# A change to a kernel

A Trainium2 kernel in raw Bass. Each change is traced through the code before it is run; then its result is given, and at the end why.

## The inputs

The reference program's inputs, by name, type and shape:

~~~text
x: float32 [4, 256, 256]
ctx_512: float32 [4, 256, 64]
L0_attn_W_DKV_w: float32 [64, 256]
L0_attn_W_DKV_b: float32 [64]
L0_attn_W_UK_w: float32 [2048, 64]
L0_attn_W_UK_b: float32 [2048]
L0_attn_W_UV_w: float32 [2048, 64]
L0_attn_W_UV_b: float32 [2048]
L0_attn_W_KR_w: float32 [64, 128]
L0_attn_W_KR_b: float32 [64]
L0_attn_W_DQ_w: float32 [192, 256]
L0_attn_W_DQ_b: float32 [192]
L0_attn_W_UQ_w: float32 [2048, 192]
L0_attn_W_UQ_b: float32 [2048]
L0_attn_W_QR_w: float32 [64, 128]
L0_attn_W_QR_b: float32 [64]
L0_attn_W_O_w: float32 [256, 2048]
L0_attn_W_O_b: float32 [256]
L0_xattn_W_k: float32 [64, 64]
L0_xattn_b_k: float32 [64]
L0_xattn_ln_gamma: float32 [256]
L0_xattn_ln_beta: float32 [256]
L0_ffn_w_router: float32 [256]
L0_ffn_wq: float32 [256, 2048]
L0_ffn_bq: float32 [2048]
L0_ffn_wk: float32 [256, 1024]
L0_ffn_bk: float32 [1024]
L0_ffn_wv: float32 [256, 1024]
L0_ffn_bv: float32 [1024]
L0_ffn_wo: float32 [2048, 256]
L0_ffn_w_gate: float32 [256, 1024]
L0_ffn_w_up: float32 [256, 1024]
L0_ffn_w_down: float32 [1024, 256]
L0_ffn_ln1_w: float32 [256]
L0_ffn_ln2_w: float32 [256]
L1_attn_w_qkv: float32 [768, 256]
L1_attn_b_qkv: float32 [768]
L1_attn_w_out: float32 [256, 256]
L1_attn_b_out: float32 [256]
L1_xattn_Wq: float32 [256, 256]
L1_xattn_Wkv_expand: float32 [512, 64]
L1_xattn_Wout: float32 [256, 256]
L1_ffn_gate_weight: float32 [28, 256]
L1_ffn_w_gate: float32 [28, 256, 176]
L1_ffn_w_up: float32 [28, 256, 176]
L1_ffn_w_down: float32 [28, 176, 256]
~~~

## The kernel

This version passes the check below. Parts that the changes do not touch are left out, as marked.

~~~python
from contextlib import ExitStack
import numpy as np
import concourse.bass as bass
from concourse import mybir
F32 = mybir.dt.float32
BF16 = mybir.dt.bfloat16
F32R = mybir.dt.float32r
ALU = mybir.AluOpType
ACT = mybir.ActivationFunctionType
X = mybir.AxisListType.X
NEG = -1.0e30
NCH = 39
class Queue:
# ... lines 14 to 20 left out
    def wait(self, toks):
# ... lines 22 to 25 left out
        for s, v in need.values():
            self.seen[s.name] = v
            self.ops.append(lambda e, s=s, v=v: e.wait_ge(s, v))
    def add(self, fn, toks=(), inc=True):
        self.wait(toks)
# ... lines 31 to 33 left out
        if inc:
            self.n += 1
            self.ops.append(lambda e, fn=fn: fn(e).then_inc(self.sem, 1))
# ... lines 37 to 45 left out
class DmaSem:
# ... lines 47 to 49 left out
    def load(self, q, out, in_, toks=()):
        q.wait(toks)
        self.n += 16
        q.ops.append(lambda e: e.dma_start(out, in_).then_inc(self.sem, 16))
        return (self.sem, self.n)
    def all(self):
        return (self.sem, self.n)
def tt(q, out, a, b, op, w=()):
    return q.add(lambda e: e.tensor_tensor(out, a, b, op), w)
def tsc(q, out, a, s1, s2, op0, op1=None, w=()):
    if op1 is None:
        return q.add(lambda e: e.tensor_scalar(out, a, s1, None, op0), w)
    return q.add(lambda e: e.tensor_scalar(out, a, s1, s2, op0, op1), w)
def stt(q, out, a, s, b, op0, op1, w=()):
    return q.add(lambda e: e.scalar_tensor_tensor(out=out, in0=a, scalar=s, in1=b, op0=op0, op1=op1), w)
def red(q, out, a, op, w=()):
    return q.add(lambda e: e.tensor_reduce(out, a, X, op), w)
def cp(q, out, a, w=()):
    return q.add(lambda e: e.tensor_copy(out, a), w)
def rec(q, out, a, w=()):
    return q.add(lambda e: e.reciprocal(out, a), w)
def act(q, out, a, func, w=(), bias=0.0, scale=1.0, accum=None):
    if accum is not None:
        return q.add(lambda e: e.activation(out, a, func, bias=bias, scale=scale, accum_out=accum), w)
    return q.add(lambda e: e.activation(out, a, func, bias=bias, scale=scale), w)
def acopy(q, out, a, w=()):
    return q.add(lambda e: e.activation(out, a, ACT.Copy), w)
def mm(q, out, l, r, start, stop, w=(), inc=False):
    q.k += l.dtype == F32
    return q.add(lambda e: e.matmul(out, l, r, start=start, stop=stop, skip_group_check=True), w, inc)
def tr(q, out, a, ident, w=(), inc=False):
    return q.add(lambda e: e.transpose(out, a, ident), w, inc)
def program(nc, D, out, debug=None):
    ctx = ExitStack()
    with ctx:
        def sb(name, shape, dt=F32):
            return ctx.enter_context(nc.sbuf_tensor(name, shape, dt))
        def sem(name):
            return ctx.enter_context(nc.semaphore(name))
        PE, V, A, G, SP = [Queue(sem("q_" + n), n == "pool") for n in ("pe", "dve", "act", "pool", "sp")]
        B = [ctx.enter_context(nc.psum_tensor(f"B{i}", [128, 512], F32)) for i in range(8)]
        free = [[] for _ in range(8)]
        x = sb("x", [128, 8, 256])
        xh = sb("xh", [128, 8, 256])
        xT = sb("xT", [128, 2, 1024])
        ctxT = sb("ctxT", [65, 1024])
        ident = sb("ident", [128, 128])
        utri = sb("utri", [128, 128])
        iota1 = sb("iota1", [128, 128])
        identb = sb("identb", [128, 128], BF16)
# ... lines 100 to 106 left out
        R1 = sb("R1", [128, 9248])
        R2 = sb("R2", [128, 13120])
        def view(R, off, *shape, parts=128):
            n = int(np.prod(shape))
            v = R[0:parts, off:off + n]
            if len(shape) == 2:
                v = v.rearrange("p (a b) -> p a b", b=shape[1])
            elif len(shape) == 3:
                v = v.rearrange("p (a b c) -> p a b c", b=shape[1], c=shape[2])
            return v
# ... lines 117 to 125 left out
        def load(group, out_, name, q=None, w=(), src=lambda d: d):
            if group not in dsems:
                dsems[group] = DmaSem(sem("d_" + group))
            return dsems[group].load(q or SP, out_, src(D[name]), w)
        def got(group):
            return dsems[group].all()
        def mark(name):
            MARKS.append((name, {"pe": PE.k, "dve": V.k}))
        def dump(n):
            mark(f"stage {n}")
            if debug:
# ... lines 137 to 139 left out
                t = dsems["dbg"].load(SP, D["dbg"][n], x[:, :, :], toks)
                V.wait([t])
        def barrier():
            toks = [q.now() for q in (PE, V, A, G)]
            for q in (PE, V, A, G, SP):
                q.wait(toks)
# ... lines 146 to 156 left out
        gb = sb("gb", [128, 2, 256])
# ... lines 158 to 173 left out
        load("k", gb[:, :, :], "gb", A)
        load("k", wrb[:, :], "wrb", A)
        load("k", utri[:, :], "utri", A)
        load("k", iota1[:, :], "iota1", A)
# ... lines 178 to 183 stand in the diff
        rope = sb("rope", [128, 2, 128])
        load("f", fgu[:, :, :], "fgu")
        load("f", fwd[:, :, :], "fwd")
        load("f", rope[:, :, :], "rope")
        load("f", bqkv[:, :], "bqkv")
        fg = fgu[:, :, :].rearrange("p a b -> p (a b)")
        w1q = fg[:, 0:1536].rearrange("p (a b) -> p a b", a=2)
        b1q = fg[:, 1536:2304]
        w1o = fg[:, 2304:2816].rearrange("p (a b) -> p a b", a=2)
        b1o = fg[:, 2816:3072]
        xq = sb("xq", [128, 2, 4, 128])
        xk = sb("xk", [64, 4, 128])
        xv = fg[0:64, 3584:3840]
        xo = fg[:, 3072:3584].rearrange("p (a b) -> p a b", a=2)
        gt = sb("gt", [128, 2, 28])
        selm = bqkv[0:84, 0:NCH * 64].bitcast(BF16)
# ... lines 200 to 206 left out
        def ln(t, w, eps=1e-5):
            a = V.add(lambda e: e.bn_stats(st[:, t, :], x[:, t, :]), w)
            a = V.add(lambda e: e.bn_aggr(mv[:, t, :], st[:, t, :]), [a])
            a = tsc(V, rs[:, t:t + 1], mv[:, t, 1:2], eps, None, ALU.add, w=[a])
            a = tt(G, rs[:, t:t + 1], rs[:, t:t + 1], mh[:, 0:1], ALU.pow, [a, t_mh])
            return tsc(V, xh[:, t, :], x[:, t, :], mv[:, t, 0:1], rs[:, t:t + 1], ALU.subtract, ALU.mult, [a])
        def lnx(tiles, w):
            for t in tiles:
                a = V.add(lambda e, t=t: e.bn_stats(st[:, t, :], x[:, t, :]), w)
                a = V.add(lambda e, t=t: e.bn_aggr(mv[:, t, :], st[:, t, :]), [a])
                a = tsc(V, rs[:, t:t + 1], mv[:, t, 1:2], 1e-5, None, ALU.add, w=[a])
                rs_t[t] = tt(G, rs[:, t:t + 1], rs[:, t:t + 1], mh[:, 0:1], ALU.pow, [a, t_mh])
            yield
            for t in tiles:
                xh_t[t] = tsc(V, xh[:, t, :], x[:, t, :], mv[:, t, 0:1], rs[:, t:t + 1], ALU.subtract, ALU.mult, [rs_t[t]])
            yield
        rs_t, xh_t = {}, {}
        def xpose(t, w, bank, eng=None):
# ... lines 225 to 235 left out
        c2 = Carve(R2, 13120)
# ... lines 237 to 252 left out
        O = [c3(2, 128) for _ in range(2)]
# ... lines 254 to 264 left out
        SA = float(128) ** -0.5
# ... lines 266 to 401 left out
        for _ in latents(0, [0, 1, 2, 3, 4, 5]):
# ... lines 403 to 418 left out
        for _ in offsets(0, 3):
# ... lines 420 to 503 left out
        def OP(j):
# ... lines 505 to 512 left out
            if p == 7:
                xv_ = x[:, 2 * b:2 * b + 2, :]
# ... lines 515 to 520 left out
        def tick(n=1):
            for _ in range(n):
                while more and next(more[0], "end") == "end":
                    more.pop(0)
        QP(0)
# ... lines 526 to 541 stand in the diff
                OP(j - 4)
                if (j - 4) % 8 == 7:
                    more.append(x0((j - 4) // 8))
            tick()
# ... lines 546 to 550 left out
        c2 = Carve(R2, 13120)
# ... lines 552 to 588 left out
        a2 = mm(PE, B[2][:, 4:8], ones[:, :], mT[:, 0, :], False, True, (), True)
# ... lines 590 to 603 left out
        free[3], free[4] = [t_x], [t_cs]
# ... lines 605 to 607 left out
        for hf in range(2):
# ... lines 609 to 642 left out
        for i, (eng, h0, nh) in enumerate(((V, 16, 4), (G, 20, 4), (V, 0, 4), (G, 4, 4), (V, 8, 4), (V, 12, 4))):
# ... lines 644 to 656 left out
        qk_t = {}
        for i, h0 in enumerate([16, 20, 0, 4, 8, 12]):
# ... lines 659 to 665 left out
        SF = float(128) ** -0.5
# ... lines 667 to 710 left out
        for hf in range(2):
# ... lines 712 to 721 left out
            th = view(R2, 4096 + hf * 512, 512)
# ... lines 723 to 727 left out
        for nm, dst in (("w1q", w1q), ("b1q", b1q), ("w1o", w1o), ("b1o", b1o), ("xv", xv), ("xo", xo)):
# ... lines 729 to 731 left out
        a2 = tt(V, xs1, xs1, xs, ALU.subtract, [t_h, t_x1])
        a = tt(V, xs1, B[6][:, 0:256], xs1, ALU.add, [a, a2])
        a = tsc(V, xs1, xs1, sm[:, 2:3], None, ALU.mult, w=[a, t_gate])
        for b in range(4):
            bk = (0, 2)[b % 2]
            for c in range(2):
                a2 = mm(PE, B[bk][:, c * 256:c * 256 + 256], SelT[:, 2 * b + c, :], xs1, True, True,
                        [a, t_selT] + free[bk], c == 1)
            xv_ = x[:, 2 * b:2 * b + 2, :]
# ... lines 741 to 746 left out
        def over_r1(name, *shape):
            nonlocal r1_at
            t = nc.alloc_sbuf_tensor_at(name, [128, *shape], F32R, offset=r1_at)
# ... lines 750 to 757 stand in the diff
        ul_ = [over_r1(f"ul{i}", 512) for i in range(2)]
        dh_ = [over_r1(f"dh{i}", 256) for i in range(4)]
        dl_ = [over_r1(f"dl{i}", 256) for i in range(4)]
        c2 = Carve(R2, 13120)
# ... lines 762 to 767 stand in the diff
        Sx = [sT(256) for _ in range(2)]
        oa = [sT(256) for _ in range(2)]
        ms = [c2(16) for _ in range(2)]
        oaT = [c2(2, 128) for _ in range(2)]
# ... lines 772 to 858 stand in the diff
                z_t[b] = zsem[b].load(SP, zin[b % 2], src, [w_t[t - 1], w_t[t]] + ([zt_t[b - 2]] if b >= 2 else []))
        def l1a_out(b):
            for q in range(2):
# ... lines 862 to 870 left out
                op_t[q] = m
                m = tt(V, x[:, t, :], B[1][:, 256:512], x[:, t, :], ALU.add, [m])
                free[1] = [m]
# ... lines 874 to 892 stand in the diff
        kT_ = [c2(4, 256) for _ in range(2)]
# ... lines 894 to 906 stand in the diff
        t_ng = G.add(lambda e: e.tensor_copy(negx3[:, 2, :], negm[:, 0, :]))
        negx = negx3[:, :, :]
        pre = {}
        last_S, last_PV, ox_t, on_t, ot_t = {}, {}, {}, {}, {}
# ... lines 911 to 957 stand in the diff
            mm(PE, B[bk][:, 0:384], identb[:, :], negx, True, False, pre[b] + free[bk] + [t_ng])
            mm(PE, B[bk][:, 0:128], Q[:, 0:128], Kk[:, 0:128], False, True)
            a = mm(PE, B[bk][:, 128:384], Q[:, 128:256], Kk[:, 0:256], False, True, (), True)
            last_S[b] = a
# ... lines 962 to 968 left out
            a = act(A, Px[m][:, 1:3, :].rearrange("p a b -> p (a b)"), B[bk][:, 128:384], ACT.Exp, (),
                    bias=mxx[m][:, 3:4], scale=SX)
            free[bk] = [a]
            xP[i] = a
# ... lines 973 to 1057 stand in the diff
        m8b = [c2(8) for _ in range(2)]
# ... lines 1059 to 1121 stand in the diff
        usp, dsp, g_t, h_t, hrd, hp_t, up_pe = {}, {}, {}, {}, {}, {}, {}
        LAG = 2
        def fetch(n):
            if n < len(steps):
                ring_t[n] = rd[n % NR].load(SP, ring[n % NR], D["wmo"][steps[n][1], :, :], ring_free[n % NR])
# ... lines 1127 to 1133 stand in the diff
                a = acopy(A, dh_[d][:, :], r[:, 512:768], [hrd[n - 4]] if n >= 4 else [])
                b = tt(G, dl_[d][:, :], r[:, 512:768], dh_[d][:, :], ALU.subtract, [a])
                dsp[n] = [a, b]
                ring_free[n % NR] = [b]
                fetch(n + NR)
        def three(out_, lh, ll, rh, rl, start, stop, w, inc=False):
            mm(PE, out_, lh, rh, start, False, w)
            mm(PE, out_, lh, rl, False, False)
            return mm(PE, out_, ll, rh, False, stop, (), inc)
        def moe_up(n):
            hf, c = steps[n]
# ... lines 1145 to 1164 stand in the diff
            free[bk[2]] = [t1]
            m = n % 3
            w = [t1] + ([hrd[n - 3]] if n >= 3 else [])
            a1 = acopy(A, hh_[m][:, :], th, w)
            a2 = tt(G, hl_[m][:, :], th, hh_[m][:, :], ALU.subtract, [a1])
# ... lines 1170 to 1172 left out
        def moe_down(n):
            hf, c = steps[n]
# ... lines 1175 to 1178 left out
            for q in range(4):
                qs = slice(q * 128, q * 128 + 128)
                a = three(B[2 + q // 2][:, (q % 2) * 256:(q % 2) * 256 + 256], hh_[m][:, qs], hl_[m][:, qs],
# ... lines 1182 to 1188 stand in the diff
                    b = tt(V, xv_, B[2 + q][:, :].rearrange("p (q n) -> p q n", q=2), xv_, ALU.add, [a])
                    free[2 + q] = [b]
                    outs.append(dsems["out"].load(SP, D["outv"][:, t0:t0 + 2, :], xv_, [b]))
        def moe(hf):
            n0 = hf * NCH
# ... lines 1194 to 1200 stand in the diff
        dsems["out"] = DmaSem(sem("d_out"))
        for n in range(NR):
            fetch(n)
        def drive(main, side, ratio):
            due = 0.0
            for _ in main:
                due += ratio
                while side is not None and due >= 1.0:
                    due -= 1.0
                    if next(side, "end") == "end":
# ... lines 1211 to 1228 stand in the diff
        if debug:
            SP.wait([dsems["dbg"].all()])
        SP.wait([dsems["out"].all()])
        SP.wait([q.now() for q in (PE, V, A, G)])
# ... lines 1233 to 1269 left out
    hd = lambda w: w.reshape(16, 128, -1).transpose(1, 0, 2)
# ... lines 1271 to 1322 left out
def extra(nc, D, o):
    D["scr"] = nc.dram_tensor("scr", (4, 16, 256, 16), F32).ap()
    D["outv"] = o.rearrange("b (c p) n -> p (b c) n", p=128)
DEBUG = None
def kernel(**inputs):
# ... lines 1328 to 1331 left out
    for name, a in lay(inputs).items():
        arrays[f"in_{name}"] = a
        D[name] = nc.dram_tensor(f"in_{name}", a.shape, mybir.dt.from_np(a.dtype), kind="ExternalInput").ap()
    o = nc.dram_tensor("out_0", (4, 256, 256), F32, kind="ExternalOutput").ap()
    extra(nc, D, o)
    if DEBUG:
        D["dbg"] = nc.dram_tensor("dbg", (5, 128, 8, 256), F32, kind="ExternalOutput").ap()
# ... lines 1339 to 1343 left out
~~~

## The check

Each version is built for the chip and then run in the instruction-level simulator with its race detector on. The run must end, and the outputs must be finite and agree with the reference within bounds. A version can fail by a data race, a semaphore race, a deadlock, NaN or inf, wrong values, a read of memory that it has not written, or a refusal by the build. The simulator fills memory that was never written with NaN and refuses most reads of bytes that still belong to an earlier tile.

## Change 1, to the kernel above

~~~diff
--- before.py
+++ after.py
@@ -178,6 +178,7 @@
         load("kb", identb[:, :], "identb", A)
         load("kb", negm[:, :, :], "negm", A)
         bqkv = sb("bqkv", [128, 4096])
+        fwo_base = (nc.sbuf_base + 31) // 32 * 32
         fwo = sb("fwo", [128, 16, 256])
         fgu = sb("fgu", [128, 2, 2048])
         fwd = sb("fwd", [128, 8, 256])
@@ -526,16 +527,13 @@
         for j in range(NP + 4):
             if j < NP:
                 S(j)
-            tick()
             if 1 <= j <= NP:
                 T(j - 1)
-            tick()
             if j + 1 < NP:
                 QP(j + 1)
             tick()
             if 2 <= j <= NP + 1:
                 PV(j - 2)
-            tick()
             if 3 <= j <= NP + 2:
                 OTr(j - 3)
             if 4 <= j:
@@ -750,8 +748,10 @@
             r1_at += 4 * int(np.prod(shape))
             assert r1_at <= r1_base + 4 * 9248
             return t
-        xTh = over_r1("xTh", 2, 512)
-        xTl = over_r1("xTl", 2, 512)
+        xTh = [over_r1("xTh", 2, 512)]
+        xTl = [over_r1("xTl", 2, 512)]
+        xTh.append(nc.alloc_sbuf_tensor_at("xTh1", [128, 2, 512], F32R, offset=fwo_base))
+        xTl.append(nc.alloc_sbuf_tensor_at("xTl1", [128, 2, 512], F32R, offset=fwo_base + 4096))
         hh_ = [over_r1(f"hh{i}", 512) for i in range(3)]
         hl_ = [over_r1(f"hl{i}", 512) for i in range(3)]
         uh_ = [over_r1(f"uh{i}", 512) for i in range(2)]
@@ -762,6 +762,7 @@
         fwo_ = fwo[:, :, :].rearrange("p a b -> p (a b)")
         fwd_ = fwd[:, :, :].rearrange("p a b -> p (a b)")
         pr = fwo_
+        pr2 = view(R1, 2048, 4096)
         bq = Carve(bqkv, 4096, 2496)
         q1 = [bq(768) for _ in range(2)]
         sT = Carve(SelT[:, :, :].rearrange("p a b -> p (a b)"), 1024)
@@ -772,87 +773,53 @@
         zin = [c2(2, 256) for _ in range(2)]
         wsem = [DmaSem(sem(f"d_scrw{t}")) for t in range(8)]
         zsem = [DmaSem(sem(f"d_scrr{b}")) for b in range(4)]
-        w_t, z_t, zt_t, op_t, oT_t, l1_t, prr = {}, {}, {}, {}, {}, {}, {}
+        w_t, z_t, zt_t, op_t, oT_t, l1_t, prr, prr2, qk_t, m2_t = {}, {}, {}, {}, {}, {}, {}, {}, {}, {}
         V.wait([got("m")])
-        def l1a_proj(t):
-            a = ln(t, [])
-            a = xpose(t, [a], 0)
-            s = t % 2
+        def l1a_mm(t):
             xs_ = [xT[:, k, t * 128:t * 128 + 128] for k in range(2)]
             for k in range(2):
-                b = mm(PE, B[0][:, :], xs_[k], w1q[:, k, 0:512], k == 0, k == 1, [a, got("m")] + free[0], k == 1)
-            w = [l1_t[t - 2]] if t - 2 in l1_t else []
-            free[0] = [tt(V, q1[s][:, 0:512], B[0][:, :], b1q[:, 0:512], ALU.add, [b] + w)]
+                a = mm(PE, B[1][:, :], xs_[k], w1q[:, k, 0:512], k == 0, k == 1, [xt_t[t], got("m")] + free[1], k == 1)
             for k in range(2):
-                b = mm(PE, B[1][:, 0:256], xs_[k], w1q[:, k, 512:768], k == 0, k == 1, free[1], k == 1)
-            b = tt(V, q1[s][:, 512:768], B[1][:, 0:256], b1q[:, 512:768], ALU.add, [b])
-            free[1] = [b]
-            return b
-        def l1a_attn(t, pool, ready):
+                b = mm(PE, B[7][:, 0:256], xs_[k], w1q[:, k, 512:768], k == 0, k == 1, free[7], k == 1)
+            qk_t[t] = (a, b)
+        def l1a_add(t):
+            a, b = qk_t[t]
             s = t % 2
-            q3 = q1[s][:, 0:256].rearrange("p (h o d) -> p h o d", o=1, d=16)
-            k3 = q1[s][:, 256:512].rearrange("p (o g d) -> p o g d", o=1, d=16).to_broadcast([128, 4, 16, 16])
-            sh = [128, 4, 16, 16]
-            reds = []
-            engs = [G, V, G, V] if pool else [V] * 4
-            mt = []
-            for i in range(4):
-                pv4 = pr[:, i * 1024:(i + 1) * 1024].rearrange("p (h g d) -> p h g d", g=16, d=16)
-                mt.append(tt(engs[i], pv4, q3[:, 4 * i:4 * i + 4].to_broadcast(sh), k3, ALU.mult, [ready] + prr.get(i, [])))
-                if not pool:
-                    yield
-            for i in ((1, 3, 0, 2) if pool else range(4)):
-                pv4 = pr[:, i * 1024:(i + 1) * 1024].rearrange("p (h g d) -> p h g d", g=16, d=16)
-                Sv = Sx[s][:, i * 64:i * 64 + 64].rearrange("p (h g) -> p h g", g=16)
-                a = red(V, Sv, pv4, ALU.add, [mt[i]])
-                prr[i] = [a]
-                yield
+            w = m2_t.get(t - 2, [])
+            c = tt(V, q1[s][:, 0:512], B[1][:, :], b1q[:, 0:512], ALU.add, [a] + w)
+            free[1] = [c]
+            c = tt(V, q1[s][:, 512:768], B[7][:, 0:256], b1q[:, 512:768], ALU.add, [b])
+            free[7] = [c]
+            qk_t[t] = c
+        SH = [128, 4, 16, 16]
+        def m1(eng, t, i):
+            q3 = q1[t % 2][:, 0:256].rearrange("p (h o d) -> p h o d", o=1, d=16)
+            k3 = q1[t % 2][:, 256:512].rearrange("p (o g d) -> p o g d", o=1, d=16).to_broadcast(SH)
+            pv4 = pr[:, i * 1024:(i + 1) * 1024].rearrange("p (h g d) -> p h g d", g=16, d=16)
+            m1_t[i] = tt(eng, pv4, q3[:, 4 * i:4 * i + 4].to_broadcast(SH), k3, ALU.mult, [qk_t[t]] + prr.get(i, []))
+        m1_t = {}
+        def r1(t, i):
+            pv4 = pr[:, i * 1024:(i + 1) * 1024].rearrange("p (h g d) -> p h g d", g=16, d=16)
+            Sv = Sx[t % 2][:, i * 64:i * 64 + 64].rearrange("p (h g) -> p h g", g=16)
+            a = red(V, Sv, pv4, ALU.add, [m1_t[i]] + m2_t.get(t - 2, []))
+            prr[i] = [a]
+            return a
+        def smax1(t, a):
+            s = t % 2
             Sv = Sx[s].rearrange("p (h g) -> p h g", g=16)
             a = red(V, ms[s], Sv, ALU.max, [a])
-            msb = ms[s].rearrange("p (h o) -> p h o", o=1).to_broadcast([128, 16, 16])
-            a = tt(V, Sv, Sv, msb, ALU.subtract, [a])
-            a = act(A, Sx[s], Sx[s], ACT.Exp, [a], scale=1.0 / 16.0)
-            yield
+            a = tt(V, Sv, Sv, ms[s].rearrange("p (h o) -> p h o", o=1).to_broadcast([128, 16, 16]), ALU.subtract, [a])
+            return act(A, Sx[s], Sx[s], ACT.Exp, [a], scale=1.0 / 16.0)
+        def smax2(t, a):
+            s = t % 2
+            Sv = Sx[s].rearrange("p (h g) -> p h g", g=16)
             a = red(V, ms[s], Sv, ALU.add, [a])
             a = rec(V, ms[s], ms[s], [a])
-            a = tt(V, Sv, Sv, msb, ALU.mult, [a])
-            yield
-            tP = a
-            mt = []
-            if pool:
-                for i in range(4):
-                    Pg = Sx[s].rearrange("p (h g o) -> p g h o", g=16, o=1)[:, 4 * i:4 * i + 4].to_broadcast(sh)
-                    vg = q1[s][:, 512 + 64 * i:512 + 64 * i + 64].rearrange("p (g o d) -> p g o d", o=1, d=16).to_broadcast(sh)
-                    pv4 = pr[:, i * 1024:(i + 1) * 1024].rearrange("p (g h d) -> p g h d", h=16, d=16)
-                    mt.append(tt(engs[i], pv4, Pg, vg, ALU.mult, [tP] + prr[i]))
-                n = 0
-                for i in (1, 0, 3, 2):
-                    for g in range(4):
-                        a = mm(PE, B[0][:, 0:256], ident[:, :], pr[:, i * 1024 + g * 256:i * 1024 + g * 256 + 256],
-                               n == 0, n == 15, [mt[i]] + free[0], g == 3)
-                        n += 1
-                    prr[i] = [a]
-                a = acopy(A, oa[s], B[0][:, 0:256], [a] + ([oT_t[t - 2]] if t - 2 in oT_t else []))
-                free[0] = [a]
-                l1_t[t] = a
-                yield
-            else:
-                for i in range(4):
-                    P4 = Sx[s][:, i * 64:i * 64 + 64].rearrange("p (h o g) -> p h o g", o=1, g=16).to_broadcast(sh)
-                    vd = q1[s][:, 512:768].rearrange("p (o g d) -> p o d g", o=1, d=16).to_broadcast(sh)
-                    pv4 = pr[:, i * 1024:(i + 1) * 1024].rearrange("p (h d g) -> p h d g", g=16, d=16)
-                    mt.append(tt(V, pv4, P4, vd, ALU.mult, [tP] + prr[i]))
-                    yield
-                for i in range(4):
-                    pv4 = pr[:, i * 1024:(i + 1) * 1024].rearrange("p (h d g) -> p h d g", g=16, d=16)
-                    a = red(V, oa[s][:, i * 64:i * 64 + 64].rearrange("p (h d) -> p h d", d=16), pv4, ALU.add,
-                            [mt[i]] + ([oT_t[t - 2]] if t - 2 in oT_t else []))
-                    prr[i] = [a]
-                    yield
-                l1_t[t] = a
+            return tt(V, Sv, Sv, ms[s].rearrange("p (h o) -> p h o", o=1).to_broadcast([128, 16, 16]), ALU.mult, [a])
+        def to_scr(t, a):
             b, c = divmod(t, 2)
             dst = D["scr"][b, :, c * 128:c * 128 + 128, :].rearrange("h n d -> n h d")
-            w_t[t] = wsem[t].load(SP, dst, oa[s].rearrange("p (h d) -> p h d", d=16), [a])
+            w_t[t] = wsem[t].load(SP, dst, oa[t % 2].rearrange("p (h d) -> p h d", d=16), [a])
             oT_t[t] = w_t[t]
             if c == 1:
                 src = D["scr"][b].rearrange("(q h) (m l) d -> (h m) q (l d)", q=2, l=16)
@@ -874,19 +841,106 @@
                 x3_t[t] = tt(V, x[:, t, :], x[:, t, :], b1o, ALU.add, [m])
                 yield
         x3_t = {}
-        def l1a(tiles, pool):
-            ready = l1a_proj(tiles[0])
+        def l1a_three(tiles):
+            def m2(eng, t, i):
+                Pg = Sx[t % 2].rearrange("p (h g o) -> p g h o", g=16, o=1)[:, 4 * i:4 * i + 4].to_broadcast(SH)
+                vg = q1[t % 2][:, 512 + 64 * i:576 + 64 * i].rearrange("p (g o d) -> p g o d", o=1, d=16).to_broadcast(SH)
+                pv4 = pr2[:, i * 1024:(i + 1) * 1024].rearrange("p (g h d) -> p g h d", h=16, d=16)
+                return tt(eng, pv4, Pg, vg, ALU.mult, [p_t[t]] + prr2.get(i, []))
+            def sums(t, ii):
+                for i in ii:
+                    for g in range(4):
+                        a = mm(PE, B[0][:, 0:256], ident[:, :], pr2[:, i * 1024 + g * 256:i * 1024 + g * 256 + 256],
+                               i == 1 and g == 0, i == 2 and g == 3, [mt[t][i]] + free[0], g == 3)
+                    prr2[i] = [a]
+                if ii[-1] == 2:
+                    a = acopy(A, oa[t % 2], B[0][:, 0:256], [a] + ([oT_t[t - 2]] if t - 2 in oT_t else []))
+                    free[0] = [a]
+                    l1_t[t] = a
+                    to_scr(t, a)
+            p_t, mt = {}, {}
+            l1a_mm(tiles[0])
+            l1a_add(tiles[0])
+            yield
+            for i, e in ((0, G), (1, V), (2, G), (3, V)):
+                m1(e, tiles[0], i)
             yield
             for t in tiles:
-                nxt = ready
-                if t + 1 in tiles:
-                    nxt = l1a_proj(t + 1)
+                nx = t + 1 in tiles
+                r1(t, 1)
+                if nx:
+                    l1a_mm(t + 1)
+                yield
+                r1(t, 3)
+                if t - 1 in mt:
+                    sums(t - 1, (1, 3))
+                yield
+                if nx:
+                    l1a_add(t + 1)
+                r1(t, 0)
+                yield
+                a = r1(t, 2)
+                yield
+                a = smax1(t, a)
+                yield
+                if t - 1 in mt:
+                    sums(t - 1, (0, 2))
+                if nx:
+                    m1(G, t + 1, 0)
+                    m1(V, t + 1, 1)
                     yield
-                yield from l1a_attn(t, pool, ready)
-                ready = nxt
+                    m1(G, t + 1, 2)
+                    m1(V, t + 1, 3)
+                    yield
+                p_t[t] = smax2(t, a)
+                yield
+                mt[t] = {}
+                for i, j in ((1, 0), (3, 2)):
+                    mt[t][i] = m2(V, t, i)
+                    mt[t][j] = m2(G, t, j)
+                    yield
+                m2_t[t] = list(mt[t].values())
                 if t % 2 == 0 and t != tiles[0]:
                     yield from l1a_out(t // 2 - 1)
-            for _ in range(3):
+            t = tiles[-1]
+            sums(t, (1, 3))
+            yield
+            sums(t, (0, 2))
+            for _ in range(5):
+                yield
+            yield from l1a_out(t // 2)
+        def l1a_one(tiles):
+            l1a_mm(tiles[0])
+            l1a_add(tiles[0])
+            yield
+            for t in tiles:
+                s = t % 2
+                if t + 1 in tiles:
+                    l1a_mm(t + 1)
+                for i in range(4):
+                    m1(V, t, i)
+                    yield
+                    a = r1(t, i)
+                    yield
+                a = smax1(t, a)
+                if t + 1 in tiles:
+                    l1a_add(t + 1)
+                yield
+                tP = smax2(t, a)
+                yield
+                for i in range(4):
+                    P4 = Sx[s][:, i * 64:i * 64 + 64].rearrange("p (h o g) -> p h o g", o=1, g=16).to_broadcast(SH)
+                    vd = q1[s][:, 512:768].rearrange("p (o g d) -> p o d g", o=1, d=16).to_broadcast(SH)
+                    pv4 = pr[:, i * 1024:(i + 1) * 1024].rearrange("p (h d g) -> p h d g", g=16, d=16)
+                    a = tt(V, pv4, P4, vd, ALU.mult, [tP] + prr[i])
+                    yield
+                    a = red(V, oa[s][:, i * 64:i * 64 + 64].rearrange("p (h d) -> p h d", d=16), pv4, ALU.add,
+                            [a] + ([oT_t[t - 2]] if t - 2 in oT_t else []))
+                    prr[i] = [a]
+                    yield
+                m2_t[t] = [a]
+                to_scr(t, a)
+            for _ in range(6):
                 yield
             yield from l1a_out(tiles[-1] // 2)
         qT_ = [c2(4, 256) for _ in range(2)]
@@ -894,13 +948,13 @@
         va = [c2(2, 16, 17) for _ in range(2)]
         Px = [c2(3, 128) for _ in range(4)]
         PTx = [c2(3, 128) for _ in range(4)]
-        OxT = c2(4, 256)
+        OxT = [c2(4, 256), view(fwd_, 1024, 4, 256)]
         Ox = view(fwd_, 0, 2, 256)
         OTx = view(fwd_, 512, 2, 256)
         mxx = [c2(4) for _ in range(4)]
         rcx = c2(2, 16)
         t_v1 = [G.add(lambda e, s=s: e.memset(va[s][:, :, :, 16:17], 1.0)) for s in range(2)][-1]
-        t_ox = G.add(lambda e: e.memset(OxT, 0.0))
+        t_ox = [G.add(lambda e, i=i: e.memset(OxT[i], 0.0)) for i in range(2)][-1]
         negx3 = sb("negx3", [128, 3, 128], BF16)
         G.add(lambda e: e.memset(negx3[:, 1, :], 0.0))
         G.add(lambda e: e.tensor_copy(negx3[:, 0, :], negm[:, 0, :]), [got("kb")])
@@ -911,47 +965,68 @@
         xP, xT_t, xPT, xPV = {}, {}, {}, {}
         SX = 0.25
         x4_t = {}
-        def l1x_pre(b):
+        def xbank(b):
+            return (2, 3, 4, 5, 6) if b < 2 else (0, 0, 1, 7, 1)
+        def l1x_kv(b):
             s = b % 2
-            for t in (2 * b, 2 * b + 1):
-                a = ln(t, [x3_t[t]])
-                a = xpose(t, [a], 6, V)
+            bk = xbank(b)[4]
             bs = slice(b * 256, b * 256 + 256)
             w = [last_S[b - 2]] if b >= 2 else []
             toks = []
-            yield
+            for g in range(2):
+                for cc in range(2):
+                    m = mm(PE, B[bk][:, cc * 256:cc * 256 + 256], xk[:, 2 * g + cc, :], ctxT[0:64, bs], True, True,
+                           [got("l")] + free[bk], cc == 1)
+                m = acopy(A, kT_[s][:, 2 * g:2 * g + 2, :], B[bk][:, :].rearrange("p (c n) -> p c n", c=2), [m] + w)
+                free[bk] = [m]
+                toks.append(m)
+                yield
+            w = [last_PV[b - 2]] if b >= 2 else []
+            for c in range(2):
+                m = mm(PE, B[bk][:, c * 256:c * 256 + 256], ctxT[0:64, (2 * b + c) * 128:(2 * b + c) * 128 + 128], xv,
+                       True, True, [got("m")] + free[bk], c == 1)
+            for c in range(2):
+                m2 = acopy(A, va[s][:, c, :, 0:16], B[bk][:, c * 256:c * 256 + 256].rearrange("p (h d) -> p h d", d=16),
+                           [m, t_v1] + w)
+            free[bk] = [m2]
+            pre[b] = toks + [m2]
+            yield
+        def xpair(b, bk, dsts):
+            for i, t in enumerate((2 * b, 2 * b + 1)):
+                for c in range(2):
+                    a = tr(PE, B[bk][:, (2 * c + i) * 128:(2 * c + i) * 128 + 128], xh[:, t, c * 128:(c + 1) * 128],
+                           ident[:, :], [xh_t[t]] + free[bk], i == 1 and c == 1)
+            src = B[bk][:, :].rearrange("p (c n) -> p c n", c=2)
+            r = dsts(src, a)
+            free[bk] = r
+            return r
+        def l1x_pre(b):
+            s = b % 2
+            bk = xbank(b)[4]
+            bs = slice(b * 256, b * 256 + 256)
+            yield from lnx((2 * b, 2 * b + 1), [x3_t[2 * b], x3_t[2 * b + 1]])
+            a = xpair(b, bk, lambda src, a: [acopy(A, xT[:, :, bs], src, [a])])
+            yield
+            w = [last_S[b - 2]] if b >= 2 else []
             for g in range(2):
                 for cc in range(2):
                     c = 2 * g + cc
                     for k in range(2):
-                        m = mm(PE, B[7][:, cc * 256:cc * 256 + 256], xq[:, k, c, :], xT[:, k, bs],
-                               k == 0, k == 1, [a, got("l")] + free[7], k == 1 and cc == 1)
-                m = acopy(A, qT_[s][:, 2 * g:2 * g + 2, :], B[7][:, :].rearrange("p (c n) -> p c n", c=2), [m] + w)
-                free[7] = [m]
-                toks.append(m)
-                yield
-                for cc in range(2):
-                    m = mm(PE, B[6][:, cc * 256:cc * 256 + 256], xk[:, 2 * g + cc, :], ctxT[0:64, bs], True, True,
-                           free[6], cc == 1)
-                m = cp(V, kT_[s][:, 2 * g:2 * g + 2, :], B[6][:, :].rearrange("p (c n) -> p c n", c=2), [m] + w)
-                free[6] = [m]
-                toks.append(m)
-                yield
-            w = [last_PV[b - 2]] if b >= 2 else []
-            for c in range(2):
-                m = mm(PE, B[7][:, c * 256:c * 256 + 256], ctxT[0:64, (2 * b + c) * 128:(2 * b + c) * 128 + 128], xv,
-                       True, True, free[7], c == 1)
-            for c in range(2):
-                m2 = acopy(A, va[s][:, c, :, 0:16], B[7][:, c * 256:c * 256 + 256].rearrange("p (h d) -> p h d", d=16),
-                           [m, t_v1] + w)
-            free[7] = [m2]
-            pre[b] = toks + [m2]
-            yield
+                        m = mm(PE, B[bk][:, cc * 256:cc * 256 + 256], xq[:, k, c, :], xT[:, k, bs],
+                               k == 0, k == 1, a + [got("l")] + free[bk], k == 1 and cc == 1)
+                m = acopy(A, qT_[s][:, 2 * g:2 * g + 2, :], B[bk][:, :].rearrange("p (c n) -> p c n", c=2), [m] + w)
+                free[bk] = [m]
+                pre[b].append(m)
+                if g == 0:
+                    yield
+            preq[b] = True
+            yield
+        preq = {}
         def xs_step(b, h):
             i = b * 16 + h
             s = b % 2
             c, j = divmod(h, 4)
-            bk = 2 + i % 2
+            bk = xbank(b)[i % 2]
             r = slice(32 * j, 32 * j + 32)
             Q = qT_[s][r, c, :]
             Kk = kT_[s][r, c, :]
@@ -973,85 +1048,97 @@
         def xt_step(b, h):
             i = b * 16 + h
             m = i % 4
+            bk = xbank(b)[2]
             for c in range(3):
-                a = tr(PE, B[4][:, c * 128:c * 128 + 128], Px[m][:, c, :], ident[:, :], [xP[i]] + free[4], c == 2)
+                a = tr(PE, B[bk][:, c * 128:c * 128 + 128], Px[m][:, c, :], ident[:, :], [xP[i]] + free[bk], c == 2)
             xT_t[i] = a
             w = [a] + ([xPV[i - 4]] if i >= 4 else [])
-            a = acopy(A, PTx[m], B[4][:, 0:384].rearrange("p (c n) -> p c n", c=3), w)
-            free[4] = [a]
+            a = acopy(A, PTx[m], B[bk][:, 0:384].rearrange("p (c n) -> p c n", c=3), w)
+            free[bk] = [a]
             xPT[i] = a
         def xpv_step(b, h):
             i = b * 16 + h
             s = b % 2
             m = i % 4
             c, j = divmod(h, 4)
-            o = B[5][32 * j:32 * j + 17, 0:256]
-            mm(PE, o, va[s][:, 0, h, :], PTx[m][:, 0:2, :], True, False, [xPT[i]] + free[5])
+            bk = xbank(b)[3]
+            o = B[bk][32 * j:32 * j + 17, 0:256]
+            mm(PE, o, va[s][:, 0, h, :], PTx[m][:, 0:2, :], True, False, [xPT[i]] + free[bk])
             a = mm(PE, o[:, 128:256], va[s][:, 1, h, :], PTx[m][:, 2, :], False, True, (), True)
             xPV[i] = a
             last_PV[b] = a
             for_rows = slice(32 * j, 32 * j + 17)
-            a = cp(V, OxT[for_rows, c, :], o, [a, t_ox] + ([ox_t[b - 1]] if b - 1 in ox_t else []))
-            free[5] = [a]
+            a = cp(V, OxT[s][for_rows, c, :], o, [a, t_ox] + ([ox_t[b - 2]] if b >= 2 else []))
+            free[bk] = [a]
             ot_t[b] = a
         def x_end(b):
+            bk = xbank(b)[4]
             for qc in range(2):
                 for c in range(4):
-                    m = tr(PE, B[6][:, c * 128:c * 128 + 128], OxT[:, c, qc * 128:qc * 128 + 128], ident[:, :],
-                           [ot_t[b]] + free[6], c == 3)
+                    m = tr(PE, B[bk][:, c * 128:c * 128 + 128], OxT[b % 2][:, c, qc * 128:qc * 128 + 128], ident[:, :],
+                           [ot_t[b]] + free[bk], c == 3)
                 if qc == 1:
                     ox_t[b] = m
-                src = B[6][:, :].rearrange("p (h d) -> p h d", d=32)
+                src = B[bk][:, :].rearrange("p (h d) -> p h d", d=32)
                 a = rec(V, rcx[:, qc, :], src[:, :, 16], [m])
                 a = tt(V, Ox[:, qc, :].rearrange("p (h d) -> p h d", d=16), src[:, :, 0:16],
                        rcx[:, qc, :].rearrange("p (h o) -> p h o", o=1).to_broadcast([128, 16, 16]), ALU.mult,
                        [a] + ([on_t[b - 1]] if b - 1 in on_t else []))
-                free[6] = [a]
-            yield
+                free[bk] = [a]
+                yield
             for c in range(2):
                 for qc in range(2):
-                    m = tr(PE, B[6][:, c * 256 + qc * 128:c * 256 + qc * 128 + 128], Ox[:, qc, c * 128:c * 128 + 128],
-                           ident[:, :], [a] + free[6], c == 1 and qc == 1)
+                    m = tr(PE, B[bk][:, c * 256 + qc * 128:c * 256 + qc * 128 + 128], Ox[:, qc, c * 128:c * 128 + 128],
+                           ident[:, :], [a] + free[bk], c == 1 and qc == 1)
             on_t[b] = m
-            m = acopy(A, OTx, B[6][:, :].rearrange("p (c n) -> p c n", c=2), [m] + ([x4_pe[b - 1]] if b - 1 in x4_pe else []))
-            free[6] = [m]
+            m = acopy(A, OTx, B[bk][:, :].rearrange("p (c n) -> p c n", c=2), [m] + ([x4_pe[b - 1]] if b - 1 in x4_pe else []))
+            free[bk] = [m]
+            yield
             for qc in range(2):
                 for k in range(2):
-                    a = mm(PE, B[7][:, qc * 256:qc * 256 + 256], OTx[:, k, qc * 128:qc * 128 + 128], xo[:, k, :],
-                           k == 0, k == 1, [m] + free[7], k == 1 and qc == 1)
+                    a = mm(PE, B[bk][:, qc * 256:qc * 256 + 256], OTx[:, k, qc * 128:qc * 128 + 128], xo[:, k, :],
+                           k == 0, k == 1, [m] + free[bk], k == 1 and qc == 1)
             x4_pe[b] = a
             xv_ = x[:, 2 * b:2 * b + 2, :]
-            a = tt(V, xv_, B[7][:, :].rearrange("p (q n) -> p q n", q=2), xv_, ALU.add, [a])
-            free[7] = [a]
+            a = tt(V, xv_, B[bk][:, :].rearrange("p (q n) -> p q n", q=2), xv_, ALU.add, [a])
+            free[bk] = [a]
             x4_t[b] = a
             yield
         x4_pe = {}
-        def l1x(b0, first_pre=True):
-            if first_pre:
-                yield from l1x_pre(b0)
-            late = []
+        def l1x(b0):
             heads = [(b, h) for b in (b0, b0 + 1) for h in range(16)]
-            extra_ = []
+            extra_ = [l1x_kv(b0), l1x_kv(b0 + 1)]
+            def extra():
+                if extra_ and next(extra_[0], "end") == "end":
+                    extra_.pop(0)
+            asked = []
             for i in range(len(heads) + 4):
                 if i < len(heads):
+                    b = heads[i][0]
+                    while b not in preq:
+                        if b not in asked and 2 * b + 1 in x3_t:
+                            asked.append(b)
+                            extra_.append(l1x_pre(b))
+                        extra()
+                        yield
                     xs_step(*heads[i])
-                    if i == 6:
+                    if i >= 4 and b0 + 1 not in asked and 2 * b0 + 3 in x3_t:
+                        asked.append(b0 + 1)
                         extra_.append(l1x_pre(b0 + 1))
                 if 2 <= i <= len(heads) + 1:
                     xt_step(*heads[i - 2])
                 if i >= 4:
                     xpv_step(*heads[i - 4])
-                    if heads[i - 4][1] == 15:
-                        b = heads[i - 4][0]
+                    b, hd = heads[i - 4]
+                    if hd == 15:
                         extra_.append(x_end(b))
-                        if b == b0:
-                            extra_.append(router(2 * b, 2 * b + 1))
-                if extra_ and next(extra_[0], "end") == "end":
-                    extra_.pop(0)
-                yield
+                        extra_.append(router(b))
+                yield
+                if extra_:
+                    extra()
+                    yield
             for g in extra_:
                 yield from g
-            yield from router(2 * b0 + 2, 2 * b0 + 3)
         xTm = xT
         p30 = [c2(30) for _ in range(2)]
         r30 = [c2(30) for _ in range(2)]
@@ -1059,63 +1146,66 @@
         rr = [c2(4) for _ in range(2)]
         cwr = [c2(28) for _ in range(2)]
         cwp = [sb(f"cwp{i}", [128, 3, 28], BF16) for i in range(2)]
-        cwT = fg[0:84, 3840:4096].bitcast(BF16)
+        cwT = [fg[0:84, 3840:4096].bitcast(BF16), fwo_[0:84, 2048:2304].bitcast(BF16)]
         for i in range(2):
             G.add(lambda e, i=i: e.memset(p30[i][:, 28:29], 2.0))
             t_pad = G.add(lambda e, i=i: e.memset(p30[i][:, 29:30], 3.0))
         cw_t, cwc_t, xs_t = {}, {}, {}
-        moe_last = []
-        def router(*tiles):
-            for t in tiles:
-                s = t % 2
-                bk = 6 + s
-                hs = slice((t % 4) * 128, (t % 4) * 128 + 128)
-                a = ln(t, [x4_t[t // 2]])
-                for c in range(2):
-                    a2 = tr(PE, B[bk][:, c * 128:c * 128 + 128], xh[:, t, c * 128:c * 128 + 128], ident[:, :],
-                            [a] + free[bk], c == 1)
-                src = B[bk][:, 0:256].rearrange("p (c n) -> p c n", c=2)
-                f = acopy(A, xT[:, :, t * 128:t * 128 + 128], src, [a2])
-                h_ = acopy(A, xTh[:, :, hs], src, moe_last)
-                l_ = tt(V, xTl[:, :, hs], src, xTh[:, :, hs], ALU.subtract, [h_])
-                free[bk] = [h_, l_]
-                xs_t[t] = l_
-                yield
+        def router(b):
+            tl = (2 * b, 2 * b + 1)
+            hf, c0 = divmod(b, 2)
+            bk = xbank(b)[4]
+            hs = slice(c0 * 256, c0 * 256 + 256)
+            yield from lnx(tl, [x4_t[b]])
+            def parts(src, a):
+                f = acopy(A, xT[:, :, b * 256:b * 256 + 256], src, [a])
+                h_ = acopy(A, xTh[hf][:, :, hs], src)
+                return [tt(V, xTl[hf][:, :, hs], src, xTh[hf][:, :, hs], ALU.subtract, [h_])]
+            xs_t[b] = xpair(b, bk, parts)
+            yield
+            a = xs_t[b]
+            for s, t in enumerate(tl):
                 for k in range(2):
-                    a = mm(PE, B[bk][:, 256:284], xT[:, k, t * 128:t * 128 + 128], gt[:, k, :], k == 0, k == 1,
-                           [f, l_] + free[bk], k == 1)
-                lg = B[bk][:, 256:284]
-                a = V.add(lambda e, s=s, lg=lg: e.tensor_reduce(rr[s][:, 0:1], lg, X, ALU.max, negate=True), [a])
-                a = act(A, p30[s][:, 0:28], lg, ACT.Exp, [a, t_pad], bias=rr[s][:, 0:1], accum=rr[s][:, 1:2])
-                free[bk] = [a]
-                yield
-                a = rec(V, rr[s][:, 2:3], rr[s][:, 1:2], [a])
-                a = tsc(V, p30[s][:, 0:28], p30[s][:, 0:28], rr[s][:, 2:3], None, ALU.mult, w=[a])
-                a = V.add(lambda e, s=s: e.max(m8b[s], p30[s]), [a])
-                a = V.add(lambda e, s=s: e.match_replace(r30[s], m8b[s], p30[s], 0.0), [a])
-                a = tt(V, r30[s][:, 0:28], p30[s][:, 0:28], r30[s][:, 0:28], ALU.subtract, [a])
-                a = red(V, rr[s][:, 3:4], r30[s][:, 0:28], ALU.add, [a])
-                a = tsc(V, rr[s][:, 3:4], rr[s][:, 3:4], 1e-20, None, ALU.add, w=[a])
-                a = rec(V, rr[s][:, 3:4], rr[s][:, 3:4], [a])
-                a = tsc(V, cwr[s], r30[s][:, 0:28], rr[s][:, 3:4], None, ALU.mult, w=[a])
-                w = [cw_t[t - 2]] if t >= 2 else []
-                a = cp(V, cwp[s][:, 0, :], cwr[s], [a] + w)
-                a = tt(V, cwr[s], cwr[s], cwp[s][:, 0, :], ALU.subtract, [a])
-                a = cp(V, cwp[s][:, 1, :], cwr[s], [a])
-                a = tt(V, cwr[s], cwr[s], cwp[s][:, 1, :], ALU.subtract, [a])
-                a = cp(V, cwp[s][:, 2, :], cwr[s], [a])
-                yield
-                pb = B[bk][:, :].bitcast(BF16)
-                a = tr(PE, pb[0:84, 0:128], cwp[s][:, :, :].rearrange("p a b -> p (a b)"), identb[:, :],
-                       [a] + free[bk], True)
-                cw_t[t] = a
-                a = cp(V, cwT[:, hs], pb[0:84, 0:128], [a] + moe_last)
-                free[bk] = [a]
-                cwc_t[t] = a
-                yield
+                    m = mm(PE, B[bk][:, s * 32:s * 32 + 28], xT[:, k, t * 128:t * 128 + 128], gt[:, k, :], k == 0, k == 1,
+                           a + free[bk], k == 1)
+            for s, t in enumerate(tl):
+                lg = B[bk][:, s * 32:s * 32 + 28]
+                m = V.add(lambda e, s=s, lg=lg: e.tensor_reduce(rr[s][:, 0:1], lg, X, ALU.max, negate=True), [m])
+            for s, t in enumerate(tl):
+                lg = B[bk][:, s * 32:s * 32 + 28]
+                a = act(A, p30[s][:, 0:28], lg, ACT.Exp, [m, t_pad], bias=rr[s][:, 0:1], accum=rr[s][:, 1:2])
+            free[bk] = [a]
+            yield
+            tk = [[a], [a]]
+            for f in (lambda s, w: rec(V, rr[s][:, 2:3], rr[s][:, 1:2], w),
+                      lambda s, w: tsc(V, p30[s][:, 0:28], p30[s][:, 0:28], rr[s][:, 2:3], None, ALU.mult, w=w),
+                      lambda s, w: V.add(lambda e: e.max(m8b[s], p30[s]), w),
+                      lambda s, w: V.add(lambda e: e.match_replace(r30[s], m8b[s], p30[s], 0.0), w),
+                      lambda s, w: tt(V, r30[s][:, 0:28], p30[s][:, 0:28], r30[s][:, 0:28], ALU.subtract, w),
+                      lambda s, w: red(V, rr[s][:, 3:4], r30[s][:, 0:28], ALU.add, w),
+                      lambda s, w: tsc(V, rr[s][:, 3:4], rr[s][:, 3:4], 1e-20, None, ALU.add, w=w),
+                      lambda s, w: rec(V, rr[s][:, 3:4], rr[s][:, 3:4], w),
+                      lambda s, w: tsc(V, cwr[s], r30[s][:, 0:28], rr[s][:, 3:4], None, ALU.mult, w=w),
+                      lambda s, w: cp(V, cwp[s][:, 0, :], cwr[s], w + ([cw_t[b - 1]] if b else [])),
+                      lambda s, w: tt(V, cwr[s], cwr[s], cwp[s][:, 0, :], ALU.subtract, w),
+                      lambda s, w: cp(V, cwp[s][:, 1, :], cwr[s], w),
+                      lambda s, w: tt(V, cwr[s], cwr[s], cwp[s][:, 1, :], ALU.subtract, w),
+                      lambda s, w: cp(V, cwp[s][:, 2, :], cwr[s], w)):
+                for s in range(2):
+                    tk[s] = [f(s, tk[s])]
+            yield
+            pb = B[bk][:, :].bitcast(BF16)
+            for s in range(2):
+                a = tr(PE, pb[0:84, s * 128:s * 128 + 128], cwp[s][:, :, :].rearrange("p a b -> p (a b)"), identb[:, :],
+                       tk[s] + free[bk], True)
+            cw_t[b] = a
+            a = cp(V, cwT[hf][:, hs], pb[0:84, 0:256], [a])
+            free[bk] = [a]
+            cwc_t[b] = a
+            yield
         NR = 2
         ring = [c2(768) for _ in range(NR)]
-        thb = [view(fwd_, 1024 + 512 * i, 512) for i in range(2)]
+        thb = [gb[:, :, :].rearrange('p a b -> p (a b)'), sb('thb', [128, 512])[:, :]]
         rd = [DmaSem(sem(f"ring{i}")) for i in range(NR)]
         steps = [(hf, c) for hf in range(2) for c in range(NCH)]
         ring_t, ring_free = {}, [[] for _ in range(NR)]
@@ -1127,7 +1217,7 @@
         def wsplit(n):
             if n < len(steps):
                 s, r, d = n % 2, ring[n % NR], n % 4
-                w = [ring_t[n]] + ([up_pe[n - 2]] if n >= 2 else [])
+                w = [ring_t[n]] + ([up_pe[n - 2]] if n >= 2 else [l1_t[5]])
                 a = acopy(A, uh_[s][:, :], r[:, 0:512], w)
                 b = tt(G, ul_[s][:, :], r[:, 0:512], uh_[s][:, :], ALU.subtract, [a])
                 usp[n] = [a, b]
@@ -1145,20 +1235,21 @@
             s = n % 2
             Wh = uh_[s][:, :].rearrange("p (j m) -> p j m", m=128)
             Wl = ul_[s][:, :].rearrange("p (j m) -> p j m", m=128)
-            bk = [4 + (3 * n + i) % 4 for i in range(3)]
+            bk = [4, 5, 6]
             for u in range(2):
                 for k in range(2):
-                    a = three(B[bk[u]][:, :], Wh[:, 2 * k + u, :], Wl[:, 2 * k + u, :], xTh[:, k, :], xTl[:, k, :],
-                              k == 0, k == 1, usp[n] + [xs_t[4 * hf + q] for q in range(4)] + free[bk[u]], k == 1)
+                    a = three(B[bk[u]][:, :], Wh[:, 2 * k + u, :], Wl[:, 2 * k + u, :], xTh[hf][:, k, :], xTl[hf][:, k, :],
+                              k == 0, k == 1, usp[n] + xs_t[2 * hf] + xs_t[2 * hf + 1] + free[bk[u]], k == 1)
                 if u == 0:
                     g_ = a
+                    t1 = act(A, thb[s], B[4][:, :], ACT.Silu, [g_] + ([hp_t[n - 2]] if n >= 2 else []))
+                    free[bk[0]] = [t1]
+                    yield
             up_pe[n] = a
-            a = mm(PE, B[bk[2]][:, :], selm[:, c * 128:c * 128 + 128], cwT, True, True,
-                   [cwc_t[4 * hf + q] for q in range(4)] + [got("lb")] + free[bk[2]], True)
+            a = mm(PE, B[bk[2]][:, :], selm[:, c * 128:c * 128 + 128], cwT[hf], True, True,
+                   [cwc_t[2 * hf], cwc_t[2 * hf + 1]] + [got("lb")] + free[bk[2]], True)
             gp, up, cb = [B[i][:, :] for i in bk]
             th = thb[s]
-            t1 = act(A, th, gp, ACT.Silu, [g_] + ([hp_t[n - 2]] if n >= 2 else []))
-            free[bk[0]] = [t1]
             t1 = tt(V, th, up, th, ALU.mult, [t1, a])
             free[bk[1]] = [t1]
             t1 = tt(V, th, cb, th, ALU.mult, [t1])
@@ -1182,7 +1273,6 @@
                           dh_[n % 4][:, :], dl_[n % 4][:, :], False, c == NCH - 1, h_t[n] + dsp[n], q == 3)
             hrd[n] = a
             if c == NCH - 1:
-                moe_last[:] = [a]
                 for q in range(2):
                     t0 = 4 * hf + 2 * q
                     xv_ = x[:, t0:t0 + 2, :]
@@ -1194,7 +1284,8 @@
             for c in range(NCH + LAG):
                 if c < NCH:
                     wsplit(n0 + c + 1)
-                    moe_up(n0 + c)
+                    yield from moe_up(n0 + c)
+                    yield
                 if c >= LAG:
                     moe_down(n0 + c - LAG)
                 yield
@@ -1211,18 +1302,29 @@
                         side = None
             return side
         mark("L1 start")
-        for _ in l1a(range(0, 4), True):
+        for tl in ((0, 1), (2, 3, 4, 5, 6, 7)):
+            for _ in lnx(tl, []):
+                pass
+        xt_t = {}
+        for t in range(8):
+            xt_t[t] = xpose(t, [xh_t[t]], 2 + t % 4)
+        xt_t = {t: xt_t[7] for t in range(8)}
+        side = l1a_three(range(0, 6))
+        while 1 not in x3_t:
+            next(side)
+        mark("L1A b0")
+        side = drive(l1x(0), side, 0.8)
+        for _ in side or ():
             pass
-        mark("L1A h0")
-        side = l1a(range(4, 8), False)
-        side = drive(l1x(0), side, 1.0)
         wsplit(0)
         mark("L1X h0")
-        side = drive(moe(0), side, 2.0)
+        def second():
+            yield from l1a_one(range(6, 8))
+            yield from l1x(2)
+        side = drive(moe(0), second(), 1.2)
+        mark("MoE h0")
         for _ in side or ():
             pass
-        mark("MoE h0")
-        drive(l1x(2), None, 0)
         mark("L1X h1")
         drive(moe(1), None, 0)
         mark("end")
~~~

### Trace

1. Hunks in order.
- `fwo_base`: the aligned SBUF address taken just before `fwo`.
- Layer-0 loop: three `tick()` calls removed, one kept.
- `xTh`, `xTl` become lists; the second pair is allocated under new names `xTh1`, `xTl1` at `fwo_base` and `fwo_base + 4096`, F32R.
- `pr2 = view(R1, 2048, 4096)`.
- `l1a_mm`/`l1a_add` (B1, B7), `m1`, `r1`, `smax1/2`, `to_scr`.
- `l1a_three` (sums in B0 from `pr2`), `l1a_one`.
- `OxT` doubled, second at `fwd_` 1024:2048; `t_ox` memsets both.
- `xbank`: (2,3,4,5,6) for b<2, (0,0,1,7,1) otherwise; `l1x_kv`, `xpair`, `l1x_pre`, `x_end`, `l1x`.
- `cwT[1]` at `fwo_` 2048:2304; `router` per pair; `moe_last` removed.
- `thb` moved to `gb` and a new tensor; `wsplit` waits on `l1_t[5]` for n<2.
- `moe_up`: banks 4,5,6, now a generator; new driver.

2. Byte map of R1, assuming `r1_at` starts at `r1_base`, in floats: `xTh[0]` 0:1024, `xTl[0]` 1024:2048, `hh_` 2048:3584, `hl_` 3584:5120, `uh_` 5120:6144, `ul_` 6144:7168, `dh_`, `dl_` to 9216. `pr2` is 2048:6144, under the name R1, over `hh_`, `hl_`, `uh_`. Are the first writers of those ordered after the last `pr2` reader? `wsplit(0)` and `wsplit(1)` wait on `l1_t[5]`, the `acopy` after the last `sums` matmul. `hh_` is written after `t1`, which follows matmuls waiting on `usp[n]`. `hl_` follows `a1`. `[l1_t[5]]` closes it.

3. Byte map of `fwo`: `pr` is floats 0:4096. `xTh1` covers 0:1024, `xTl1` 1024:2048, `cwT[1]` 2048:2304. Last `pr` user is `l1a_one` on tile 7. `router(2)` writes `xTh[1]` on A after `xh_t[4]`, which V produces later than those reductions and after waits on V tokens; `second()` issues `l1x(2)` only after `l1a_one` has ended. The chain `xpair` transposes, then `acopy`, orders it. Each F32R tensor is written under its own name before `three` reads it: `hs` 0:256 by b=2, 256:512 by b=3. `cwT[1]` likewise is written under `fwo` before the `selm` matmul.

4. `l1a_three`, by hand. Prologue: `l1a_mm(0)`, `l1a_add(0)`, four `m1`. Trip t=0: `r1(0,1)` reads `m1_t[1]` of tile 0; `l1a_add(1)` writes `q1[1]`. `m1(G,1,0)` waits on `qk_t[1]` and `prr[0]`. Trip t=1: `l1a_add(2)` overwrites `q1[0]` and waits on `m2_t[0]`, all four `m2` tokens, G's included. `r1(t,·)` overwriting `Sx[s]` waits on `m2_t[t-2]`. `m2(·,t,i)` waits on `prr2[i]` of tile t-1, set by `sums(t-1)` earlier in the trip. Accumulation in B0: `start` at i=1,g=0, the first issued, stop at i=2,g=3; 16 matmuls. No transposes into B0 are printed between the halves for b<2. Tile 5: final `sums` sets `l1_t[5]`, `w_t[5]`. `l1a_out(0)` at t=2 needs `z_t[0]`, set by `sums(1,(0,2))` in the same trip. Consistent; most of `l1a_out` is left out.

5. `t_ox`: two G memsets, readers wait on the second only. Program order on GpSimd does not order different cores, but each core finishes its share of the first memset before it starts the second, and the second completes only when all eight cores are done. Is `fwd_` 1024:2048 free then? Its layer-0 reads lie before lines left out; possible hazard, not shown.

6. Banks in `l1x(0)` beside `l1a_three`: side uses B0, B1, B7; main uses 2 to 6. The initial `xpose` uses 2 to 5 through `free`. Disjoint.

7. Banks in `moe(0)` beside `second()`: MoE uses B4, B5, B6 and accumulates in B2, B3; `second()` uses B0, B1, B7. In `l1x(2)`, B1 serves both `xt_step` and the extras (`l1x_kv`, `xpair`, `x_end`, `router`). Does an extra yield while holding B1 with an unread result? `l1x_kv`: copy issued, `free[bk]` set before each yield. `l1x_pre`, `x_end`: each segment ends with its reader and `free[bk]`. `router`: `xpair` sets `free[bk]` to the V subtract, which waits on `h_`. Each segment is self-contained.

8. PSUM readers in `parts`: `f` and `h_` on A, then `tt(V, xTl…, src, …, [h_])`. V reads the bank after A's second read completes. `h_ = acopy(A, xTh…, src)` has no wait but follows `f`, which waited on the transposes, on the same queue. Gate matmuls read `xT` written by `f` and wait on V's token, which follows `h_`; A's semaphore counts `f` as the earlier increment, so count of `h_` implies both. Closed by `[h_]`.

9. Router softmax: both reduces on V, `m` is the second; the acts wait on `m`, so V is off the bank. The V count covers `rr[0]`. `tk = [[a],[a]]` uses the second act. The first reduce waits on the last matmul (s=1,k=1). Two groups share the bank at columns 0:28 and 32:60, the first complete before the second `start`; the Trainium skill, "PSUM — Partial Sum Buffer", states that `first_mm` clears bits, not data, so the first logits survive.

10. `xs_step` for b≥2 uses B0 on every head, waiting on `free[0]`, the last Exp. Lines 962 to 968, with the V max, are left out; the Exp takes its bias from `mxx`. No overlap shown.

11. `moe_up`: Silu on B4 writes `thb[s]` after `hp_t[n-2]`. B5 for step n waits on `free[5]`, V's first multiply of n-1; B6 on `free[6]`. V's `t1` waits on `[t1, a]`, the `selm` matmul, later on PE than the B5 group. Matmuls complete in order per the Trainium skill, "TensorE: Matmul & The Clock Gate". First Silu write to `gb`: its last reader is in layer 0, behind V and PE chains.

12. Removed waits. `moe_last` guarded `xTh`, `cwT`; halves now have separate buffers. Old `xpose(t,[a],6,V)` rewriting `xT`: the new A copy to `xT[:, :, bs]` follows `x3_t`, downstream of `l1a_mm` of those tiles. `OxT[s]` waits on `ox_t[b-2]`; for b=2,3 these exist after `l1x(0)` drains its extras. `on_t[b-1]`, `x4_pe[b-1]`, `cw_t[b-1]` exist because extras run one after another. `l1x_kv` dropped nothing: `got("l")`, `got("m")` added.

13. Generator logic. `l1x(0)` appends `l1x_pre(1)` only once `x3_t[3]` exists, set at t=4 by the side, which advances 0.8 per yield. `pre[b]` is set by `l1x_kv` before `l1x_pre` appends, by queue order. `l1x(2)` needs `x3_t[5]`, `x3_t[7]`: from `l1a_out(2)`, drained before `wsplit(0)`, and `l1a_out(3)`. `zt_t[b-2]` for b=2,3 is set in left-out lines. `lnx((2..7))` at start fills `xh_t`; later `lnx` rewrites `xh` after `x3_t`, downstream of the transposes through `xt_t[7]`. `xt_t[7]` standing for all eight depends on `xpose`'s engine choice, left out. The tick removal only delays `more`; its drain is left out.

14. Space: new `thb` 2048 bytes plus 1024 floats in `c2` unchanged; the total cannot be formed.

15. No certain fault shows in the printed lines. The riskiest new access is `pr2` under `uh_`/`hh_`, closed by `[l1_t[5]]`; next are the orderings of steps 5 and 13, which rest on left-out lines and would appear as a race. The forecast is a pass.

Verdict before the run: it passes the check (chance of passing: 57 in 100).

### Result

The version passed the check.

## Why change 1 passed

A near version failed with a data race:

~~~text
PsumBankConflict: PSUM bank conflict (core 0): Activation READ(B6) and the earlier DVE READ(B6) both use PSUM bank 6, partitions 0-31, and nothing orders them: the earlier instruction is DVE instruction #843 and engine Activation is only synchronized with DVE instructions through #842.
Prior Instruction I-6653 : DVE TensorReduce out=[dt.float32@R2_set+11036:[[13120, 128], [1, 1]]] in=[dt.float32@B6_set+32:[[512, 128], [1, 28]]] op=AluOpType.max axis=AxisListType.X negate=True  update:S[q_dve]++1
[cut]
~~~

From that version to this one:

~~~diff
--- before.py
+++ after.py
@@ -1171,6 +1171,8 @@
             for s, t in enumerate(tl):
                 lg = B[bk][:, s * 32:s * 32 + 28]
-                a = V.add(lambda e, s=s, lg=lg: e.tensor_reduce(rr[s][:, 0:1], lg, X, ALU.max, negate=True), [m])
-                a = act(A, p30[s][:, 0:28], lg, ACT.Exp, [a, t_pad], bias=rr[s][:, 0:1], accum=rr[s][:, 1:2])
+                m = V.add(lambda e, s=s, lg=lg: e.tensor_reduce(rr[s][:, 0:1], lg, X, ALU.max, negate=True), [m])
+            for s, t in enumerate(tl):
+                lg = B[bk][:, s * 32:s * 32 + 28]
+                a = act(A, p30[s][:, 0:28], lg, ACT.Exp, [m, t_pad], bias=rr[s][:, 0:1], accum=rr[s][:, 1:2])
             free[bk] = [a]
             yield
~~~

The place most open to breakage is the rewritten `router`, which puts both tiles' logits in one PSUM bank, B6 for b<2 (`xbank(b)[4]`): columns 0:28 for s=0 and 32:60 for s=1.

In the near version one loop issued reduce, then Exp, per tile. The s=0 Exp waited only on the s=0 reduce. The s=1 reduce waited only on the matmul token `m`, so it could read B6 while ScalarE read it. The message names that reduce: I-6653, `in=B6_set+32`, DVE #843, with Activation synchronized only through #842. The Activation instruction's own line is cut from the message; it is the s=0 Exp, since the s=1 Exp waits on the s=1 reduce.

This version splits the loop. `m = V.add(... tensor_reduce ..., [m])` chains both reduces and leaves `m` as the s=1 token, and each Exp waits on `[m, t_pad]`, so VectorE has left the bank first.

The rule comes from the Trainium skill, "PSUM — Partial Sum Buffer": two engines in one bank and quadrant collide, reads against reads and disjoint columns included. The message agrees. The original `router` was safe with `[a, t_pad]` because each tile had its own bank, `bk = 6 + s`, with one reduce per bank. The chip: not run.

The trace in hindsight. Step 9 decided it: "the acts wait on `m`, so V is off the bank", the very line the near version lacked. The last step ranked `pr2` as riskiest instead; a version without `[l1_t[5]]` is not run.

Step 1 is false in "one kept": the hunk keeps one `tick()`, but the loop keeps a second, the `tick()` printed after `more.append(x0((j - 4) // 8))`. Step 14's "1024 floats in `c2` unchanged" holds: `c2` still carves one `OxT` of 4×256 = 1024 floats, and the second lies in `fwd_` 1024:2048.

Steps 2 (`r1_base`), 4, 5, 10, 11 (the last reader of `gb`), 13 and 14 rested on left-out lines or an assumption. The pass settles for the simulator the `t_ox` token, `xt_t[7]` standing for all eight tiles and the `more` drain; the build settles the SBUF space.

To carry over. When a change packs two tiles' results into one PSUM bank that VectorE and ScalarE both read, check that each ScalarE read and each VectorE read of that bank are ordered, one way or the other, not only the two for the same columns.
